# Layer-0 operand buffers folded in place, with a deeper VectorE product ring and re-placed GpSimd steps and gathers

A Trainium2 kernel in raw Bass, reviewed for correctness before it was run.

## The reference

~~~python
import numpy as np
import jax
import jax.numpy as jnp
def _softmax(x, axis=-1):
    return jax.nn.softmax(x, axis=axis)
def _gelu(x):
    return jax.nn.gelu(x, approximate=True)
def _silu(x):
    return jax.nn.silu(x)
def _sigmoid(x):
    return jax.nn.sigmoid(x)
def _layernorm(x, axis=-1, eps=1e-05):
    m = jnp.mean(x, axis=axis, keepdims=True)
    v = jnp.var(x, axis=axis, keepdims=True)
    return (x - m) / jnp.sqrt(v + eps)
def _scatter_add(tgt, idx, src, axis=0):
    return tgt.at[idx].add(src)
def _segment_sum(src, seg, n):
    return jax.ops.segment_sum(src, seg, n)
kernel_name = 'mk_dlrm_tower_d1_rec_r8_22454a'
def setup_inputs(seed: int=0):
    np.random.seed(seed)
    _w = jnp.asarray
    def _rec_inputs():
        import jax
        import jax.numpy as jnp
        _tk = jax.random.key(seed)
        dense_ctx = jax.random.normal(jax.random.fold_in(_tk, 190), (1024, 16), jnp.float32)
        ids = jnp.stack([jax.random.randint(jax.random.fold_in(_tk, 200 + f), (1024,), 0, v, jnp.int32) for f, v in enumerate([12500, 125000, 12500, 12500, 1000, 1250, 1250, 1250, 125000, 1250, 1250, 1250, 1000, 1000, 12500, 1000, 1000, 125000, 1000, 1000, 12500, 12500, 1250, 1250, 1000, 12500, 125000, 12500, 12500, 1000, 1000, 125000])], axis=1)
        tbl_0 = 0.05 * jax.random.normal(jax.random.fold_in(_tk, 500 + 0), (12500, 16), jnp.float32)
        tbl_1 = 0.05 * jax.random.normal(jax.random.fold_in(_tk, 500 + 1), (125000, 16), jnp.float32)
        tbl_2 = 0.05 * jax.random.normal(jax.random.fold_in(_tk, 500 + 2), (12500, 16), jnp.float32)
        tbl_3 = 0.05 * jax.random.normal(jax.random.fold_in(_tk, 500 + 3), (12500, 16), jnp.float32)
        tbl_4 = 0.05 * jax.random.normal(jax.random.fold_in(_tk, 500 + 4), (1000, 16), jnp.float32)
        tbl_5 = 0.05 * jax.random.normal(jax.random.fold_in(_tk, 500 + 5), (1250, 16), jnp.float32)
        tbl_6 = 0.05 * jax.random.normal(jax.random.fold_in(_tk, 500 + 6), (1250, 16), jnp.float32)
        tbl_7 = 0.05 * jax.random.normal(jax.random.fold_in(_tk, 500 + 7), (1250, 16), jnp.float32)
        tbl_8 = 0.05 * jax.random.normal(jax.random.fold_in(_tk, 500 + 8), (125000, 16), jnp.float32)
        tbl_9 = 0.05 * jax.random.normal(jax.random.fold_in(_tk, 500 + 9), (1250, 16), jnp.float32)
        tbl_10 = 0.05 * jax.random.normal(jax.random.fold_in(_tk, 500 + 10), (1250, 16), jnp.float32)
        tbl_11 = 0.05 * jax.random.normal(jax.random.fold_in(_tk, 500 + 11), (1250, 16), jnp.float32)
        tbl_12 = 0.05 * jax.random.normal(jax.random.fold_in(_tk, 500 + 12), (1000, 16), jnp.float32)
        tbl_13 = 0.05 * jax.random.normal(jax.random.fold_in(_tk, 500 + 13), (1000, 16), jnp.float32)
        tbl_14 = 0.05 * jax.random.normal(jax.random.fold_in(_tk, 500 + 14), (12500, 16), jnp.float32)
        tbl_15 = 0.05 * jax.random.normal(jax.random.fold_in(_tk, 500 + 15), (1000, 16), jnp.float32)
        tbl_16 = 0.05 * jax.random.normal(jax.random.fold_in(_tk, 500 + 16), (1000, 16), jnp.float32)
        tbl_17 = 0.05 * jax.random.normal(jax.random.fold_in(_tk, 500 + 17), (125000, 16), jnp.float32)
        tbl_18 = 0.05 * jax.random.normal(jax.random.fold_in(_tk, 500 + 18), (1000, 16), jnp.float32)
        tbl_19 = 0.05 * jax.random.normal(jax.random.fold_in(_tk, 500 + 19), (1000, 16), jnp.float32)
        tbl_20 = 0.05 * jax.random.normal(jax.random.fold_in(_tk, 500 + 20), (12500, 16), jnp.float32)
        tbl_21 = 0.05 * jax.random.normal(jax.random.fold_in(_tk, 500 + 21), (12500, 16), jnp.float32)
        tbl_22 = 0.05 * jax.random.normal(jax.random.fold_in(_tk, 500 + 22), (1250, 16), jnp.float32)
        tbl_23 = 0.05 * jax.random.normal(jax.random.fold_in(_tk, 500 + 23), (1250, 16), jnp.float32)
        tbl_24 = 0.05 * jax.random.normal(jax.random.fold_in(_tk, 500 + 24), (1000, 16), jnp.float32)
        tbl_25 = 0.05 * jax.random.normal(jax.random.fold_in(_tk, 500 + 25), (12500, 16), jnp.float32)
        tbl_26 = 0.05 * jax.random.normal(jax.random.fold_in(_tk, 500 + 26), (125000, 16), jnp.float32)
        tbl_27 = 0.05 * jax.random.normal(jax.random.fold_in(_tk, 500 + 27), (12500, 16), jnp.float32)
        tbl_28 = 0.05 * jax.random.normal(jax.random.fold_in(_tk, 500 + 28), (12500, 16), jnp.float32)
        tbl_29 = 0.05 * jax.random.normal(jax.random.fold_in(_tk, 500 + 29), (1000, 16), jnp.float32)
        tbl_30 = 0.05 * jax.random.normal(jax.random.fold_in(_tk, 500 + 30), (1000, 16), jnp.float32)
        tbl_31 = 0.05 * jax.random.normal(jax.random.fold_in(_tk, 500 + 31), (125000, 16), jnp.float32)
        _rk = jax.random.fold_in(_tk, 7)
        W_top1 = 0.0693375 * jax.random.normal(jax.random.fold_in(_tk, 801), (208, 512), jnp.float32)
        W_top2 = 0.0441942 * jax.random.normal(jax.random.fold_in(_tk, 802), (512, 256), jnp.float32)
        W_top3 = 0.0625 * jax.random.normal(jax.random.fold_in(_tk, 803), (256, 1), jnp.float32)
        b_top1 = jnp.zeros((512,), jnp.float32)
        b_top2 = jnp.zeros((256,), jnp.float32)
        return (dense_ctx, ids, tbl_0, tbl_1, tbl_2, tbl_3, tbl_4, tbl_5, tbl_6, tbl_7, tbl_8, tbl_9, tbl_10, tbl_11, tbl_12, tbl_13, tbl_14, tbl_15, tbl_16, tbl_17, tbl_18, tbl_19, tbl_20, tbl_21, tbl_22, tbl_23, tbl_24, tbl_25, tbl_26, tbl_27, tbl_28, tbl_29, tbl_30, tbl_31, W_top1, b_top1, W_top2, b_top2, W_top3)
    dense_ctx, ids, tbl_0, tbl_1, tbl_2, tbl_3, tbl_4, tbl_5, tbl_6, tbl_7, tbl_8, tbl_9, tbl_10, tbl_11, tbl_12, tbl_13, tbl_14, tbl_15, tbl_16, tbl_17, tbl_18, tbl_19, tbl_20, tbl_21, tbl_22, tbl_23, tbl_24, tbl_25, tbl_26, tbl_27, tbl_28, tbl_29, tbl_30, tbl_31, W_top1, b_top1, W_top2, b_top2, W_top3 = _rec_inputs()
    def _L0_rec_setup():
        import jax, jax.numpy as jnp
        import numpy as np
        B, M, D = (2048, 32, 16)
        LAYERS = [64, 64, 64]
        key = jax.random.key(seed)
        ks = jax.random.split(key, 4)
        inp = {'embeddings': jax.random.normal(ks[0], (B, M, D), dtype=jnp.float32)}
        hk_1 = M
        for i, hk in enumerate(LAYERS):
            scale = (2.0 / (M * hk_1 + hk)) ** 0.5
            inp[f'W{i}'] = jax.random.normal(ks[i + 1], (M, hk_1, hk), dtype=jnp.float32) * scale
            hk_1 = hk
        return inp
    _L0_rec_all = _L0_rec_setup()
    _L0_rec_in = {k: v for k, v in _L0_rec_all.items() if k in ('W0', 'W1', 'W2')}
    del _L0_rec_all
    return {'dense_ctx': dense_ctx, 'ids': ids, 'tbl_0': tbl_0, 'tbl_1': tbl_1, 'tbl_2': tbl_2, 'tbl_3': tbl_3, 'tbl_4': tbl_4, 'tbl_5': tbl_5, 'tbl_6': tbl_6, 'tbl_7': tbl_7, 'tbl_8': tbl_8, 'tbl_9': tbl_9, 'tbl_10': tbl_10, 'tbl_11': tbl_11, 'tbl_12': tbl_12, 'tbl_13': tbl_13, 'tbl_14': tbl_14, 'tbl_15': tbl_15, 'tbl_16': tbl_16, 'tbl_17': tbl_17, 'tbl_18': tbl_18, 'tbl_19': tbl_19, 'tbl_20': tbl_20, 'tbl_21': tbl_21, 'tbl_22': tbl_22, 'tbl_23': tbl_23, 'tbl_24': tbl_24, 'tbl_25': tbl_25, 'tbl_26': tbl_26, 'tbl_27': tbl_27, 'tbl_28': tbl_28, 'tbl_29': tbl_29, 'tbl_30': tbl_30, 'tbl_31': tbl_31, 'W_top1': W_top1, 'b_top1': b_top1, 'W_top2': W_top2, 'b_top2': b_top2, 'W_top3': W_top3, 'L0_rec_W0': _L0_rec_in['W0'], 'L0_rec_W1': _L0_rec_in['W1'], 'L0_rec_W2': _L0_rec_in['W2']}
def reference(dense_ctx, ids, tbl_0, tbl_1, tbl_2, tbl_3, tbl_4, tbl_5, tbl_6, tbl_7, tbl_8, tbl_9, tbl_10, tbl_11, tbl_12, tbl_13, tbl_14, tbl_15, tbl_16, tbl_17, tbl_18, tbl_19, tbl_20, tbl_21, tbl_22, tbl_23, tbl_24, tbl_25, tbl_26, tbl_27, tbl_28, tbl_29, tbl_30, tbl_31, W_top1, b_top1, W_top2, b_top2, W_top3, L0_rec_W0, L0_rec_W1, L0_rec_W2):
    import jax
    import jax.numpy as jnp
    def _L0_rec_ref(embeddings, W0, W1, W2):
        import jax, jax.numpy as jnp
        import numpy as np
        B, M, D = (2048, 32, 16)
        LAYERS = [64, 64, 64]
        x0 = embeddings
        xk = x0
        outs = []
        for W in (W0, W1, W2):
            xk = jax.nn.relu(jnp.einsum('bmd,bhd,mhk->bkd', x0, xk, W))
            outs.append(jnp.sum(xk, axis=2))
        return jnp.concatenate(outs, axis=1)
    e = jnp.stack([tbl_0[ids[:, 0]], tbl_1[ids[:, 1]], tbl_2[ids[:, 2]], tbl_3[ids[:, 3]], tbl_4[ids[:, 4]], tbl_5[ids[:, 5]], tbl_6[ids[:, 6]], tbl_7[ids[:, 7]], tbl_8[ids[:, 8]], tbl_9[ids[:, 9]], tbl_10[ids[:, 10]], tbl_11[ids[:, 11]], tbl_12[ids[:, 12]], tbl_13[ids[:, 13]], tbl_14[ids[:, 14]], tbl_15[ids[:, 15]], tbl_16[ids[:, 16]], tbl_17[ids[:, 17]], tbl_18[ids[:, 18]], tbl_19[ids[:, 19]], tbl_20[ids[:, 20]], tbl_21[ids[:, 21]], tbl_22[ids[:, 22]], tbl_23[ids[:, 23]], tbl_24[ids[:, 24]], tbl_25[ids[:, 25]], tbl_26[ids[:, 26]], tbl_27[ids[:, 27]], tbl_28[ids[:, 28]], tbl_29[ids[:, 29]], tbl_30[ids[:, 30]], tbl_31[ids[:, 31]]], axis=1)
    z = _L0_rec_ref(e, L0_rec_W0, L0_rec_W1, L0_rec_W2)
    z = z.reshape(z.shape[0], -1)
    h = jnp.concatenate([z, dense_ctx], axis=1)
    h = jnp.maximum(h @ W_top1 + b_top1, 0.0)
    h = jnp.maximum(h @ W_top2 + b_top2, 0.0)
    y = h @ W_top3
    return y
_drawn_inputs = setup_inputs
def setup_inputs(seed=0):
    import zlib
    import numpy as np
    out = dict(_drawn_inputs(seed))
    spreads = {'b_top1': (0.0, 2.0), 'b_top2': (0.0, 0.8)}
    factors = {'tbl_0': 8.0,
     'tbl_1': 8.0,
     'tbl_2': 8.0,
     'tbl_3': 8.0,
     'tbl_4': 8.0,
     'tbl_5': 8.0,
     'tbl_6': 8.0,
     'tbl_7': 8.0,
     'tbl_8': 8.0,
     'tbl_9': 8.0,
     'tbl_10': 8.0,
     'tbl_11': 8.0,
     'tbl_12': 8.0,
     'tbl_13': 8.0,
     'tbl_14': 8.0,
     'tbl_15': 8.0,
     'tbl_16': 8.0,
     'tbl_17': 8.0,
     'tbl_18': 8.0,
     'tbl_19': 8.0,
     'tbl_20': 8.0,
     'tbl_21': 8.0,
     'tbl_22': 8.0,
     'tbl_23': 8.0,
     'tbl_24': 8.0,
     'tbl_25': 8.0,
     'tbl_26': 8.0,
     'tbl_27': 8.0,
     'tbl_28': 8.0,
     'tbl_29': 8.0,
     'tbl_30': 8.0,
     'tbl_31': 8.0,
     'L0_rec_W0': 3.465,
     'L0_rec_W1': 8.0,
     'L0_rec_W2': 8.0,
     'dense_ctx': 7.3}
    for name, (base, spread) in spreads.items():
        noise = np.random.default_rng([zlib.crc32(name.encode()), seed]).standard_normal(out[name].shape)
        drawn = base * np.exp(spread * noise) if base else spread * noise
        out[name] = jnp.asarray(drawn.astype(out[name].dtype))
    for name, factor in factors.items():
        out[name] = (out[name] * factor).astype(out[name].dtype)
    return out
~~~

## The kernel before

This version passed the check below.

~~~python
from contextlib import ExitStack
import concourse.bass as bass
from concourse import mybir
F32 = mybir.dt.float32
I32 = mybir.dt.int32
ALU = mybir.AluOpType
ACT = mybir.ActivationFunctionType
AX_X = mybir.AxisListType.X
P = 128
BATCH = 1024
FIELDS = 32
DIM = 16
HK = 64
LAYERS = 3
TILES = BATCH // P
PAIRS = 2 * TILES
D_CHUNK = 4
CHUNK = D_CHUNK * P
WIDE = 2 * CHUNK
ROWS = FIELDS * DIM
STEPS = FIELDS // 2
Q = P // FIELDS
SHIFT_TILES = 4
WRAP = Q * SHIFT_TILES
ROW_TILES = ROWS // P
POOL_STEPS = {(0, 1): (4, 9, 14), (0, 2): (5, 10, 14), (1, 1): (4, 9, 14), (1, 2): (3, 6, 9, 12, 15)}
POOL_STEPS_FIRST = {(0, 1): (), (0, 2): (), (1, 1): (7, 15), (1, 2): (5, 11)}
PHASES = tuple(POOL_STEPS)
DVE_RING, POOL_RING = 5, 2
GATHERED_AFTER = {(0, 1): (4, 4, 4), (0, 2): (2, 3, 3), (1, 1): (4, 4, 4), (1, 2): (0, 0, 0, 0, 0)}
L0_EARLY = {10: (0,), 12: (1,)}
L0_LATE = (2, 3)
BLOCK = 4
FIRST_STEP = {1: 0, 2: 2 * BLOCK}
H1, H2 = 512, 256
HALF = 512
REST = HK + DIM
MLP_LOADS = 16 * 6
def pool_steps(it, h, layer):
    first = isinstance(it, int) and it == 0
    return (POOL_STEPS_FIRST if first else POOL_STEPS)[h, layer]
def dve_steps(it, h, layer):
    return tuple(t for t in range(STEPS) if t not in pool_steps(it, h, layer))
def in_tile(steps, it, h, layer):
    return sum(len(steps(it, *phase)) for phase in PHASES[:PHASES.index((h, layer))])
def made_before(steps, it, h, layer):
    whole = [sum(len(steps(i, *phase)) for phase in PHASES) for i in (0, 1)]
    if isinstance(it, int) and it == 0:
        return in_tile(steps, it, h, layer)
    return whole[1] * (it - 1) + (whole[0] + in_tile(steps, it, h, layer))
assert sum(map(sum, GATHERED_AFTER.values())) == FIELDS
for _ring, _steps in ((DVE_RING, dve_steps), (POOL_RING, pool_steps)):
    assert all(sum(len(_steps(i, *phase)) for phase in PHASES) % _ring == 0 for i in (0, 1))
def cin_tower(nc, dense_ctx, ids, tables, w_top1, b_top1, w_top2, b_top2, w_top3,
              w0_ab, w0_ba, w0_diag, w1, w2, ident, out):
    with ExitStack() as ctx:
        def sb(name, shape, dt=F32):
            return ctx.enter_context(nc.sbuf_tensor(name, shape, dt))
        def psum(name, shape):
            return ctx.enter_context(nc.psum_tensor(name, shape, F32))
        def sem(name):
            return ctx.enter_context(nc.semaphore(name))
        x0_rows = nc.dram_tensor("x0_rows", (TILES * (FIELDS + WRAP), DIM * P), F32, kind="Internal").ap()
        x0_wide = sb("x0_wide", [P, 6, BLOCK * WIDE])
        dve_ring = sb("dve_ring", [P, DVE_RING, WIDE])
        pool_ring = sb("pool_ring", [P, POOL_RING, WIDE])
        l0_ring = sb("l0_ring", [P, SHIFT_TILES, WIDE])
        gathered = sb("gathered", [P, ROWS])
        x0_t = sb("x0_t", [P, ROW_TILES, P])
        x0_rot = sb("x0_rot", [P, WIDE])
        x0_shift = sb("x0_shift", [P, SHIFT_TILES, WIDE])
        squares = sb("squares", [FIELDS, WIDE])
        x_sb = [sb(f"x_sb{l}", [P, WIDE]) for l in range(2)]
        layer_out = sb("layer_out", [P, LAYERS, 2, CHUNK])
        z_half = sb("z_half", [P, P])
        z_low = sb("z_low", [HK, P])
        features = sb("features", [P, 2, BATCH])
        w0_sb = sb("w0_sb", [P, SHIFT_TILES, HK])
        w0d_sb = sb("w0d_sb", [FIELDS, HK])
        w_sb = [sb(f"w_sb{l}", [P, STEPS, HK]) for l in (1, 2)]
        ident_sb = sb("ident_sb", [P, P])
        idx = sb("idx", [P, TILES, FIELDS], I32)
        acc = [psum(f"acc{i}", [P, CHUNK]) for i in range(2)]
        x_ps = [psum(f"x_ps{l}", [P, WIDE]) for l in range(2)]
        x0_rot_ps = psum("x0_rot_ps", [P, WIDE])
        gathered1 = pool_ring[:, 0, 0:ROWS]
        w0b_sb = pool_ring[:, 1, 0:SHIFT_TILES * HK].rearrange("p (t k) -> p t k", k=HK)
        dense = pool_ring[:, 1, CHUNK:CHUNK + TILES * DIM].rearrange("p (t f) -> p t f", f=DIM)
        free0 = x0_wide[:, 0:2, :].rearrange("p a n -> p (a n)")
        free1 = x0_wide[:, 2:4, :].rearrange("p a n -> p (a n)")
        taken = [0]
        def mlp(n, rows=P):
            taken[0] += n
            return free0[0:rows, taken[0] - n:taken[0]]
        wt1 = mlp(2 * H1).rearrange("p (c j) -> p c j", c=2)
        wt2 = mlp(H1 // P * H2).rearrange("p (c j) -> p c j", j=H2)
        wt3 = mlp(H2 // P)
        b1 = mlp(H1 // P)
        b2 = mlp(H2 // P)
        y_sb = mlp(BATCH, 1)
        h1 = free1[:, 0:H1 // P * BATCH].rearrange("p (c n) -> p c n", n=BATCH)
        h2 = free1[:, H1 // P * BATCH:(H1 + H2) // P * BATCH].rearrange("p (c n) -> p c n", n=BATCH)
        weights = sem("weights")
        weights_b = sem("weights_b")
        w0_added = sem("w0_added")
        idx_loaded = sem("idx_loaded")
        idx_moved = sem("idx_moved")
        first_gathered = [sem(f"first_gathered{j}") for j in range(ROW_TILES)]
        tile1_gathered = sem("tile1_gathered")
        rows_gathered = sem("rows_gathered")
        turned_made = sem("turned_made")
        x0_t_made = sem("x0_t_made")
        x0_staged = sem("x0_staged")
        rot_loaded = sem("rot_loaded")
        shift_loaded = sem("shift_loaded")
        rot_ps_made = sem("rot_ps_made")
        squares_made = sem("squares_made")
        x0_loaded = [sem(f"x0_loaded{i}") for i in range(6)]
        l0_made = sem("l0_made")
        l0_used = sem("l0_used")
        dve_made = sem("dve_made")
        dve_used = sem("dve_used")
        pool_made = sem("pool_made")
        pool_used = sem("pool_used")
        layer_done = [sem(f"layer_done{l}") for l in range(LAYERS)]
        x_ps_made = [sem(f"x_ps_made{l}") for l in range(2)]
        x_sb_made = [sem(f"x_sb_made{l}") for l in range(2)]
        layer_out_made = sem("layer_out_made")
        z_half_made = sem("z_half_made")
        z_low_made = sem("z_low_made")
        z_made = sem("z_made")
        dense_loaded = sem("dense_loaded")
        mlp_loaded = sem("mlp_loaded")
        dense_turned = sem("dense_turned")
        dense_made = sem("dense_made")
        mlp_done = sem("mlp_done")
        h1_made = sem("h1_made")
        h2_made = sem("h2_made")
        y_made = sem("y_made")
        y_written = sem("y_written")
        def out_count(layer, p):
            if layer == 0:
                return 1 if isinstance(p, int) and p == 0 else 3 * p
            if isinstance(p, int) and p == PAIRS - 1:
                return 3 * p + (2 if layer == 1 else 3)
            return 3 * p + (2 if layer == 1 else 4)
        def block_slot(h, block):
            return 2 * h + block if block < 2 else 2 + block
        def block_loads(it, h, block):
            return 32 * (it + 1) if block < 2 else 32 * (2 * it + h + 1)
        def staged(tile):
            first = 16 * (ROW_TILES + WRAP * DIM // P)
            return first + 32 * tile
        def rows_of(tile):
            return x0_rows[bass.ts(tile, FIELDS + WRAP), :]
        def turned(j):
            first = j % 2 * CHUNK + j // 2 * P
            return x0_rot_ps[:, first:first + P]
        def step_at(layer, t):
            return (FIRST_STEP[layer] + t) % STEPS
        def x0_step(h, layer, t):
            t = step_at(layer, t)
            return x0_wide[:, block_slot(h, t // BLOCK), (t % BLOCK) * WIDE:(t % BLOCK + 1) * WIDE]
        def iterations(eng, body):
            body(0)
            with eng.Fori(1, TILES - 2) as it:
                body(it)
            body(TILES - 2)
            body(TILES - 1)
        def there(it, ahead):
            return not isinstance(it, int) or it + ahead < TILES
        block = ctx.enter_context(nc.Block())
        @block.sync
        def _(sp):
            def stage(tile, parts):
                rows = rows_of(tile).rearrange("f (d b) -> (f d) b", b=P).rearrange("(j p) b -> p j b", p=P)
                for first, src in ((0, parts), (ROW_TILES, [j for j in parts if j < WRAP * DIM // P])):
                    if src:
                        dst = rows[:, first + src[0]:first + src[-1] + 1, :]
                        sp.dma_start(dst, x0_t[:, src[0]:src[-1] + 1, :]).then_inc(x0_staged, 16)
            def load_block(tile, h, blk):
                slot = block_slot(h, blk)
                rows = rows_of(tile)[2 * BLOCK * blk:2 * BLOCK * (blk + 1), h * WIDE:(h + 1) * WIDE]
                rows = rows.rearrange("(t a) n -> a t n", a=2)
                for a in range(2):
                    dst = x0_wide[a * HK:(a + 1) * HK, slot, :].rearrange("p (t n) -> p t n", n=WIDE)
                    src = rows[a].unsqueeze(0).broadcast_to([HK, BLOCK, WIDE])
                    sp.dma_start(dst, src).then_inc(x0_loaded[slot], 16)
            def load_rot(tile, h):
                for q in range(Q):
                    rows = rows_of(tile)[q:q + FIELDS, h * WIDE:(h + 1) * WIDE]
                    sp.dma_start(x0_rot[q * FIELDS:(q + 1) * FIELDS, :], rows).then_inc(rot_loaded, 16)
            def load_shift(tile, h):
                for q in range(Q):
                    rows = rows_of(tile)[Q:, h * WIDE:(h + 1) * WIDE]
                    row = rows.ap[0][0]
                    src = bass.AP(rows.tensor, rows.offset, [[row, FIELDS], [Q * row, SHIFT_TILES], list(rows.ap[1])])
                    sp.dma_start(x0_shift[q * FIELDS:(q + 1) * FIELDS, :, :], src).then_inc(shift_loaded, 16)
            def block_read(it, h, blk):
                last = (BLOCK * blk - FIRST_STEP[2]) % STEPS + BLOCK
                def through(steps):
                    return made_before(steps, it, h, 2) + sum(t < last for t in steps(it, h, 2))
                sp.wait_ge(dve_made, through(dve_steps))
                sp.nop(nofuse=True)
                if not isinstance(it, int) or through(pool_steps) > 0:
                    sp.wait_ge(pool_made, through(pool_steps))
            def load_operands(tile, h, p):
                if h == 0:
                    sp.wait_ge(x0_staged, staged(tile))
                    sp.nop(nofuse=True)
                sp.wait_ge(squares_made, p + 2)
                sp.nop(nofuse=True)
                load_rot(tile, h)
                sp.wait_ge(l0_made, SHIFT_TILES * (p + 2))
                sp.nop(nofuse=True)
                load_shift(tile, h)
            sp.dma_start(idx[:], ids.rearrange("(t p) f -> p t f", p=P)).then_inc(idx_loaded, 16)
            sp.dma_start(dense, dense_ctx.rearrange("(t p) f -> p t f", p=P)).then_inc(dense_loaded, 16)
            sp.dma_start(ident_sb[:], ident).then_inc(weights, 16)
            sp.dma_start(w0_sb[:], w0_ab).then_inc(weights, 16)
            sp.dma_start(w0d_sb[:], w0_diag).then_inc(weights, 16)
            sp.dma_start(w_sb[0][:], w1.rearrange("m h k -> (m h) k").rearrange("(t p) k -> p t k", p=P)).then_inc(weights, 16)
            sp.dma_start(w_sb[1][:], w2.rearrange("m h k -> (m h) k").rearrange("(t p) k -> p t k", p=P)).then_inc(weights, 16)
            sp.dma_start(w0b_sb[:], w0_ba).then_inc(weights_b, 16)
            for j in range(ROW_TILES):
                sp.wait_ge(x0_t_made, j + 1)
                stage(0, [j])
                sp.wait_ge(x0_staged, 16 * (j + 1 + min(j + 1, WRAP * DIM // P)))
                if j < ROW_TILES - 1:
                    load_block(0, 0, j)
            load_rot(0, 0)
            load_shift(0, 0)
            load_block(0, 0, ROW_TILES - 1)
            sp.wait_ge(squares_made, 1)
            load_rot(0, 1)
            sp.wait_ge(l0_made, SHIFT_TILES)
            load_shift(0, 1)
            load_block(0, 1, 0)
            load_block(0, 1, 1)
            def body(it):
                for h in range(2):
                    p = 2 * it + h
                    start = h == 0 and isinstance(it, int) and it == 0
                    if not start and there(it, 1):
                        load_operands(it + 1, h, p)
                    for blk in (2, 3):
                        if h == 0 or there(it, 1):
                            block_read(it, h, blk)
                            load_block(it + h, 1 - h, blk)
                        if blk == 2 and (start or h == 1 and there(it, 2)):
                            sp.wait_ge(x0_t_made, ROW_TILES + it + h + 1)
                            stage(it + h + 1, list(range(ROW_TILES)))
                    if start:
                        load_operands(it + 1, h, p)
                    if there(it, 1):
                        for blk in (0, 1):
                            block_read(it, h, blk)
                            load_block(it + 1, h, blk)
            iterations(sp, body)
            block_read(TILES - 1, 0, 1)
            sp.dma_start(wt1[:, 0, :], w_top1[0:P, :]).then_inc(mlp_loaded, 16)
            sp.dma_start(wt1[0:REST, 1, :], w_top1[P:, :]).then_inc(mlp_loaded, 16)
            sp.dma_start(wt2, w_top2.rearrange("(c p) j -> p c j", p=P)).then_inc(mlp_loaded, 16)
            sp.dma_start(wt3, w_top3).then_inc(mlp_loaded, 16)
            sp.dma_start(b1, b_top1).then_inc(mlp_loaded, 16)
            sp.dma_start(b2, b_top2).then_inc(mlp_loaded, 16)
            sp.wait_ge(y_made, BATCH // HALF)
            sp.dma_start(out.rearrange("n a -> a n"), y_sb).then_inc(y_written, 16)
            sp.wait_ge(y_written, 16)
        @block.gpsimd
        def _(pool):
            def gather(slot, fields, into=gathered):
                for f in fields:
                    pool.indirect_dma_start(
                        into[:, f * DIM:(f + 1) * DIM], None, tables[f],
                        bass.IndirectOffsetOnAxis(ap=idx[:, slot, f:f + 1], axis=0)).then_inc(
                            (first_gathered[f * DIM // P], tile1_gathered, rows_gathered)[slot], 16)
            def phase(it, h, layer):
                p = 2 * it + h
                first = isinstance(it, int) and it == 0
                field = sum(sum(GATHERED_AFTER[phase]) for phase in PHASES[:PHASES.index((h, layer))])
                for i, t in enumerate(pool_steps(it, h, layer)):
                    n = made_before(pool_steps, it, h, layer) + i
                    if i == 0:
                        pool.wait_ge(x_sb_made[layer - 1], 4 * p + 4)
                    if first and i == 0:
                        pool.wait_ge(turned_made, 2 * ROW_TILES)
                    if layer == 1:
                        pool.wait_ge(x0_loaded[block_slot(h, t // BLOCK)], block_loads(it, h, t // BLOCK))
                    if not isinstance(n, int) or n >= POOL_RING:
                        pool.wait_ge(pool_used, n - POOL_RING + 1)
                    slot = (in_tile(pool_steps, it, h, layer) + i) % POOL_RING
                    nc.gpsimd.tensor_tensor(pool_ring[:, slot, :], x0_step(h, layer, t), x_sb[layer - 1][:],
                                            ALU.mult).then_inc(pool_made, 1)
                    if not first and there(it, 2):
                        if field == 0:
                            pool.wait_ge(rows_gathered, 16 * FIELDS * it)
                            nc.gpsimd.tensor_copy(idx[:, 2:3, :], idx[:, bass.ds(it + 2, 1), :]).then_inc(idx_moved, 1)
                            pool.wait_ge(idx_moved, it)
                            pool.wait_ge(turned_made, ROW_TILES * (it + 2))
                            pool.nop(nofuse=True)
                        gather(2, range(field, field + GATHERED_AFTER[h, layer][i]))
                        field += GATHERED_AFTER[h, layer][i]
            pool.wait_ge(idx_loaded, 16)
            gather(0, range(FIELDS))
            pool.wait_ge(w0_added, Q)
            gather(1, range(FIELDS), into=gathered1)
            pool.wait_ge(turned_made, ROW_TILES)
            gather(2, range(FIELDS))
            def body(it):
                for h, layer in PHASES:
                    phase(it, h, layer)
            iterations(pool, body)
        @block.scalar
        def _(act):
            def take_turned(tile):
                act.wait_ge(turned_made, ROW_TILES * (tile + 1))
                act.wait_ge(x0_staged, staged(tile - 1))
                rows = x0_rot_ps[:].rearrange("p (k s b) -> p s k b", k=2, b=P)[:, 0:ROW_TILES // 2]
                nc.scalar.copy(x0_t[:].rearrange("p (s k) b -> p s k b", k=2), rows).then_inc(x0_t_made, 1)
            def take_x0(p):
                act.wait_ge(rot_loaded, 16 * Q * (p + 1))
                if not isinstance(p, int) or p > 0:
                    act.wait_ge(l0_made, SHIFT_TILES * p)
                    act.wait_ge(layer_done[0], p)
                nc.scalar.copy(x0_rot_ps[:], x0_rot[:]).then_inc(rot_ps_made, 1)
                nc.scalar.activation(squares[:], x0_rot[0:FIELDS, :], ACT.Square).then_inc(squares_made, 1)
            def finish(layer, p, h, tile):
                a = acc[h]
                act.wait_ge(layer_done[layer], p + 1)
                if layer < 2:
                    for c in range(2):
                        for half in range(2):
                            nc.scalar.activation(x_ps[layer][half * HK:(half + 1) * HK, c * CHUNK:(c + 1) * CHUNK],
                                                 a[c * HK:(c + 1) * HK, :], ACT.Relu).then_inc(x_ps_made[layer], 1)
                if not isinstance(tile, int) or tile > 0:
                    act.wait_ge(z_half_made, LAYERS * (tile - 1) + (layer + 1))
                nc.scalar.activation(layer_out[:, layer, h, :], a[:], ACT.Relu).then_inc(layer_out_made, 1)
                if layer < 2:
                    act.wait_ge(layer_out_made, out_count(layer, p))
                    for c in range(2):
                        for half in range(2):
                            nc.scalar.copy(x_sb[layer][half * HK:(half + 1) * HK, c * CHUNK:(c + 1) * CHUNK],
                                           layer_out[c * HK:(c + 1) * HK, layer, h, :]).then_inc(x_sb_made[layer], 1)
            def lower(layer, tile):
                act.wait_ge(z_half_made, LAYERS * tile + (layer + 1))
                if not isinstance(tile, int) or tile + layer > 0:
                    act.wait_ge(z_made, LAYERS * tile + layer)
                nc.scalar.copy(z_low[:], z_half[HK:P, :]).then_inc(z_low_made, 1)
            act.wait_ge(dense_turned, 1)
            for c in range(2):
                nc.scalar.copy(features[HK:REST, 1, c * CHUNK:(c + 1) * CHUNK],
                               x0_rot_ps[0:DIM, c * CHUNK:(c + 1) * CHUNK]).then_inc(dense_made, 1)
            for j in range(ROW_TILES):
                act.wait_ge(turned_made, j + 1)
                nc.scalar.copy(x0_t[:, j, :], turned(j)).then_inc(x0_t_made, 1)
            take_x0(0)
            finish(0, 0, 0, 0)
            def body(it):
                for h in range(2):
                    p = 2 * it + h
                    if h == 0 or there(it, 1):
                        take_x0(p + 1)
                    finish(1, p, h, it)
                    if h == 1:
                        lower(0, it)
                    elif not (isinstance(it, int) and it == 0):
                        lower(2, it - 1)
                    if h == 0:
                        finish(0, p + 1, 1, it)
                    elif there(it, 1):
                        finish(0, p + 1, 0, it + 1)
                    if h == 1 and there(it, 2) or h == 0 and isinstance(it, int) and it == 0:
                        take_turned(it + h + 1)
                    if h == 1:
                        lower(1, it)
                    finish(2, p, h, it)
            iterations(act, body)
            lower(2, TILES - 1)
            done = 0
            for width, bias, dst, made in ((H1, b1, h1, h1_made), (H2, b2, h2, h2_made)):
                for n in range(BATCH // HALF):
                    for j in range(width // P):
                        bank = x_ps[done % 4 // 2][:, done % 2 * CHUNK:(done % 2 + 1) * CHUNK]
                        done += 1
                        act.wait_ge(mlp_done, done)
                        nc.scalar.activation(dst[:, j, n * HALF:(n + 1) * HALF], bank, ACT.Relu,
                                             bias=bias[:, j:j + 1]).then_inc(made, 1)
            for n in range(BATCH // HALF):
                done += 1
                act.wait_ge(mlp_done, done)
                nc.scalar.copy(y_sb[:, n * HALF:(n + 1) * HALF], acc[n][32 * n:32 * n + 1, :]).then_inc(y_made, 1)
        @block.vector
        def _(dve):
            def products(it, h, layer, between):
                p = 2 * it + h
                steps = dve_steps(it, h, layer)
                for i, t in enumerate(steps):
                    n = made_before(dve_steps, it, h, layer) + i
                    if i == 0:
                        dve.wait_ge(x_ps_made[layer - 1], 4 * p + 4)
                    if layer == 1 and (i == 0 or t // BLOCK > steps[i - 1] // BLOCK):
                        dve.wait_ge(x0_loaded[block_slot(h, t // BLOCK)], block_loads(it, h, t // BLOCK))
                    if not isinstance(n, int) or n >= DVE_RING:
                        dve.wait_ge(dve_used, n - DVE_RING + 1)
                    slot = (in_tile(dve_steps, it, h, layer) + i) % DVE_RING
                    nc.vector.tensor_tensor(dve_ring[:, slot, :], x0_step(h, layer, t), x_ps[layer - 1][:],
                                            ALU.mult).then_inc(dve_made, 1)
                    if i + 1 in between:
                        between[i + 1]()
            def sum_over_d(layer, tile):
                dve.wait_ge(layer_out_made, out_count(layer, 2 * tile + 1))
                if not isinstance(tile, int) or tile + layer > 0:
                    dve.wait_ge(z_low_made, LAYERS * tile + layer)
                    dve.wait_ge(z_made, LAYERS * tile + layer)
                nc.vector.tensor_reduce(z_half[:],
                                        layer_out[:, layer].rearrange("p h (d b) -> p b (h d)", b=P),
                                        AX_X, ALU.add).then_inc(z_half_made, 1)
            def join_chunks(layer, tile):
                rows = slice(HK, P) if layer == 1 else slice(0, HK)
                dve.wait_ge(z_low_made, LAYERS * tile + (layer + 1))
                nc.vector.tensor_tensor(features[rows, layer // 2, bass.ts(tile, P)], z_half[0:HK, :],
                                        z_low[:], ALU.add).then_inc(z_made, 1)
            def l0_products(p, tiles):
                for t in tiles:
                    if t == 0:
                        dve.wait_ge(rot_ps_made, p + 1)
                        dve.wait_ge(shift_loaded, 16 * Q * (p + 1))
                    if not isinstance(p, int) or p > 0:
                        dve.wait_ge(l0_used, SHIFT_TILES * (p - 1) + (t + 1))
                    nc.vector.tensor_tensor(l0_ring[:, t, :], x0_shift[:, t, :], x0_rot_ps[:],
                                            ALU.mult).then_inc(l0_made, 1)
            dve.wait_ge(weights, 80)
            dve.wait_ge(weights_b, 16)
            nc.vector.tensor_tensor(w0_sb[:, 0:SHIFT_TILES - 1, :], w0_sb[:, 0:SHIFT_TILES - 1, :],
                                    w0b_sb[:, 0:SHIFT_TILES - 1, :], ALU.add).then_inc(w0_added, 1)
            for q in range(1, Q):
                rows = slice(q * FIELDS, (q + 1) * FIELDS)
                nc.vector.tensor_tensor(w0_sb[rows, SHIFT_TILES - 1, :], w0_sb[rows, SHIFT_TILES - 1, :],
                                        w0b_sb[rows, SHIFT_TILES - 1, :], ALU.add).then_inc(w0_added, 1)
            l0_products(0, range(SHIFT_TILES))
            def body(it):
                first = isinstance(it, int) and it == 0
                for h in range(2):
                    p = 2 * it + h
                    ahead = h == 0 or there(it, 1)
                    products(it, h, 1, {i: lambda tiles=tiles: l0_products(p + 1, tiles)
                                        for i, tiles in L0_EARLY.items()} if ahead else {})
                    if h == 1:
                        sum_over_d(0, it)
                    elif not first:
                        sum_over_d(2, it - 1)
                    if ahead:
                        l0_products(p + 1, L0_LATE)
                    if h == 1:
                        products(it, h, 2, {3: lambda: join_chunks(0, it), 6: lambda: sum_over_d(1, it),
                                            10: lambda: join_chunks(1, it)})
                    else:
                        products(it, h, 2, {} if first else {3: lambda: join_chunks(2, it - 1)})
            iterations(dve, body)
            sum_over_d(2, TILES - 1)
            join_chunks(2, TILES - 1)
        @block.tensor
        def _(pe):
            def turn(j, rows=gathered):
                nc.tensor.transpose(turned(j), rows[:, j * P:(j + 1) * P],
                                    ident_sb[:]).then_inc(turned_made, 1)
            def turn_tile(tile, p):
                start = isinstance(tile, int) and tile == 1
                pe.wait_ge(tile1_gathered if start else rows_gathered, 16 * FIELDS * (1 if start else tile - 1))
                pe.wait_ge(l0_made, SHIFT_TILES * (p + 2))
                for j in range(ROW_TILES):
                    turn(j, gathered1 if start else gathered)
            def layer0(p, h):
                if not isinstance(p, int) or p > 1:
                    pe.wait_ge(layer_out_made, 3 * p - 2)
                for t in range(SHIFT_TILES):
                    pe.wait_ge(l0_made, SHIFT_TILES * p + t + 1)
                    for c in range(2):
                        last = nc.tensor.matmul(acc[h][c * HK:(c + 1) * HK, :], w0_sb[:, t, :],
                                                l0_ring[:, t, c * CHUNK:(c + 1) * CHUNK], start=(t == 0), stop=False)
                    last.then_inc(l0_used, 1)
                pe.wait_ge(squares_made, p + 1)
                for c in range(2):
                    last = nc.tensor.matmul(acc[h][c * HK:(c + 1) * HK, :], w0d_sb[:],
                                            squares[:, c * CHUNK:(c + 1) * CHUNK], start=False, stop=True)
                last.then_inc(layer_done[0], 1)
            def contract(it, h, layer, between):
                p = 2 * it + h
                pe.wait_ge(layer_out_made, out_count(layer - 1, p))
                i_dve = i_pool = 0
                for t in range(STEPS):
                    if t in pool_steps(it, h, layer):
                        pe.wait_ge(pool_made, made_before(pool_steps, it, h, layer) + i_pool + 1)
                        tile = pool_ring[:, (in_tile(pool_steps, it, h, layer) + i_pool) % POOL_RING, :]
                        used = pool_used
                        i_pool += 1
                    else:
                        pe.wait_ge(dve_made, made_before(dve_steps, it, h, layer) + i_dve + 1)
                        tile = dve_ring[:, (in_tile(dve_steps, it, h, layer) + i_dve) % DVE_RING, :]
                        used = dve_used
                        i_dve += 1
                    for c in range(2):
                        last = nc.tensor.matmul(acc[h][c * HK:(c + 1) * HK, :], w_sb[layer - 1][:, step_at(layer, t), :],
                                                tile[:, c * CHUNK:(c + 1) * CHUNK],
                                                start=(t == 0), stop=(t == STEPS - 1))
                    last.then_inc(used, 1)
                    if t == STEPS - 1:
                        n = (i_pool if used is pool_used else i_dve)
                        steps = pool_steps if used is pool_used else dve_steps
                        pe.wait_ge(used, made_before(steps, it, h, layer) + n)
                        pe.sem_inc(layer_done[layer], 1)
                    if t in between:
                        between[t]()
            pe.wait_ge(dense_loaded, 16)
            pe.wait_ge(weights, 80)
            for t in range(TILES):
                last = nc.tensor.matmul(x0_rot_ps[0:DIM, t * P:(t + 1) * P],
                                        dense[:, t, :], ident_sb[:], start=True, stop=True)
            last.then_inc(dense_turned, 1)
            pe.wait_ge(dense_made, 2)
            for j in range(ROW_TILES):
                pe.wait_ge(first_gathered[j], 16 * FIELDS // ROW_TILES)
                if j >= 2:
                    pe.wait_ge(x0_t_made, j - 1)
                turn(j)
            pe.wait_ge(w0_added, Q)
            layer0(0, 0)
            def body(it):
                for h in range(2):
                    p = 2 * it + h
                    ahead = h == 0 or there(it, 1)
                    contract(it, h, 1, {})
                    if ahead:
                        layer0(p + 1, 1 - h)
                    turns = h == 1 and there(it, 2) or h == 0 and isinstance(it, int) and it == 0
                    contract(it, h, 2, {3: lambda: turn_tile(it + h + 1, p)} if turns else {})
            iterations(pe, body)
            pe.wait_ge(mlp_loaded, MLP_LOADS)
            done = 0
            for n in range(BATCH // HALF):
                cols = slice(n * HALF, (n + 1) * HALF)
                pe.wait_ge(z_made, LAYERS * HALF // P * (n + 1))
                for j in range(H1 // P):
                    out_cols = slice(j * P, (j + 1) * P)
                    bank = x_ps[done % 4 // 2][:, done % 2 * CHUNK:(done % 2 + 1) * CHUNK]
                    if done >= 4:
                        pe.wait_ge(h1_made, done - 3)
                    nc.tensor.matmul(bank, wt1[:, 0, out_cols], features[:, 0, cols], start=True, stop=False)
                    nc.tensor.matmul(bank, wt1[0:REST, 1, out_cols], features[0:REST, 1, cols],
                                     start=False, stop=True).then_inc(mlp_done, 1)
                    done += 1
            for n in range(BATCH // HALF):
                cols = slice(n * HALF, (n + 1) * HALF)
                pe.wait_ge(h1_made, H1 // P * (n + 1) if n else 8 - 4)
                for j in range(H2 // P):
                    bank = x_ps[done % 4 // 2][:, done % 2 * CHUNK:(done % 2 + 1) * CHUNK]
                    if done - 3 <= 8:
                        pe.wait_ge(h1_made, done - 3)
                    for c in range(H1 // P):
                        last = nc.tensor.matmul(bank, wt2[:, c, j * P:(j + 1) * P], h1[:, c, cols],
                                                start=(c == 0), stop=(c == H1 // P - 1))
                    last.then_inc(mlp_done, 1)
                    done += 1
            pe.wait_ge(h2_made, H2 // P * BATCH // HALF)
            for c in range(H2 // P):
                for n in range(BATCH // HALF):
                    last = nc.tensor.matmul(acc[n][32 * n:32 * n + 1, :], wt3[:, c:c + 1],
                                            h2[:, c, n * HALF:(n + 1) * HALF],
                                            start=(c == 0), stop=(c == H2 // P - 1))
                    if c == H2 // P - 1:
                        last.then_inc(mlp_done, 1)
def kernel(**inputs):
    import numpy as np
    import concourse.bacc as bacc
    from concourse.bass_utils import run_bass_kernel_spmd
    w0 = np.asarray(inputs["L0_rec_W0"])
    q, m, t = np.meshgrid(np.arange(Q), np.arange(FIELDS), np.arange(SHIFT_TILES), indexing="ij")
    a = ((m + q) % FIELDS).reshape(P, SHIFT_TILES)
    b = ((m + Q * (t + 1)) % FIELDS).reshape(P, SHIFT_TILES)
    arrays = {"w0_ab": w0[a, b], "w0_ba": w0[b, a], "w0_diag": w0[np.arange(FIELDS), np.arange(FIELDS)],
              "ident": np.eye(P, dtype=np.float32)}
    for name in ("b_top1", "b_top2", "W_top3"):
        arrays[name] = np.asarray(inputs[name]).reshape(-1, P).T
    for name in ["dense_ctx", "ids", "W_top1", "W_top2", "L0_rec_W1", "L0_rec_W2"] + \
            [f"tbl_{f}" for f in range(FIELDS)]:
        arrays[name] = np.asarray(inputs[name])
    nc = bacc.Bacc("TRN2", target_bir_lowering=False, num_devices=1)
    ap, feed = {}, {}
    for name, value in arrays.items():
        feed[f"in_{name}"] = np.ascontiguousarray(value)
        ap[name] = nc.dram_tensor(f"in_{name}", value.shape, mybir.dt.from_np(value.dtype), kind="ExternalInput").ap()
    out = nc.dram_tensor("out_y", (BATCH, 1), F32, kind="ExternalOutput").ap()
    cin_tower(nc, ap["dense_ctx"], ap["ids"], [ap[f"tbl_{f}"] for f in range(FIELDS)], ap["W_top1"], ap["b_top1"],
              ap["W_top2"], ap["b_top2"], ap["W_top3"], ap["w0_ab"], ap["w0_ba"], ap["w0_diag"],
              ap["L0_rec_W1"], ap["L0_rec_W2"], ap["ident"], out)
    result = run_bass_kernel_spmd(nc, [feed], core_ids=[0])
    return result.results[0]["out_y"]
~~~

## The change

The change removes two SBUF buffers: layer-0 products now overwrite `x0_shift`, and the squared rows overwrite the first 32 partitions of `x0_rot`. The freed 20 KiB per partition doubles `DVE_RING` from 5 to 10, so VectorE can run further ahead of TensorE. Because TensorE now reads both operand buffers directly, their reload waits on `layer_done[0]` instead of `squares_made` and `l0_made`. GpSimd's step positions, the gather split and the placement of layer-0 products between the other products are retuned to match.

~~~diff
--- before.py
+++ after.py
@@ -22,15 +22,15 @@
 Q = P // FIELDS
 SHIFT_TILES = 4
 WRAP = Q * SHIFT_TILES
 ROW_TILES = ROWS // P
-POOL_STEPS = {(0, 1): (4, 9, 14), (0, 2): (5, 10, 14), (1, 1): (4, 9, 14), (1, 2): (3, 6, 9, 12, 15)}
+POOL_STEPS = {(0, 1): (4, 9, 14), (0, 2): (5, 10, 15), (1, 1): (4, 9, 14), (1, 2): (4, 7, 10, 13, 15)}
 POOL_STEPS_FIRST = {(0, 1): (), (0, 2): (), (1, 1): (7, 15), (1, 2): (5, 11)}
 PHASES = tuple(POOL_STEPS)
-DVE_RING, POOL_RING = 5, 2
-GATHERED_AFTER = {(0, 1): (4, 4, 4), (0, 2): (2, 3, 3), (1, 1): (4, 4, 4), (1, 2): (0, 0, 0, 0, 0)}
-L0_EARLY = {10: (0,), 12: (1,)}
-L0_LATE = (2, 3)
+DVE_RING, POOL_RING = 10, 2
+GATHERED_AFTER = {(0, 1): (3, 3, 6), (0, 2): (2, 2, 4), (1, 1): (3, 3, 6), (1, 2): (0, 0, 0, 0, 0)}
+L0_EARLY = {12: (0,)}
+L0_LATE = (1, 2, 3)
 BLOCK = 4
 FIRST_STEP = {1: 0, 2: 2 * BLOCK}
 H1, H2 = 512, 256
 HALF = 512
@@ -63,14 +63,13 @@
         x0_rows = nc.dram_tensor("x0_rows", (TILES * (FIELDS + WRAP), DIM * P), F32, kind="Internal").ap()
         x0_wide = sb("x0_wide", [P, 6, BLOCK * WIDE])
         dve_ring = sb("dve_ring", [P, DVE_RING, WIDE])
         pool_ring = sb("pool_ring", [P, POOL_RING, WIDE])
-        l0_ring = sb("l0_ring", [P, SHIFT_TILES, WIDE])
         gathered = sb("gathered", [P, ROWS])
         x0_t = sb("x0_t", [P, ROW_TILES, P])
         x0_rot = sb("x0_rot", [P, WIDE])
+        squares = x0_rot[0:FIELDS, :]
         x0_shift = sb("x0_shift", [P, SHIFT_TILES, WIDE])
-        squares = sb("squares", [FIELDS, WIDE])
         x_sb = [sb(f"x_sb{l}", [P, WIDE]) for l in range(2)]
         layer_out = sb("layer_out", [P, LAYERS, 2, CHUNK])
         z_half = sb("z_half", [P, P])
         z_low = sb("z_low", [HK, P])
@@ -116,9 +115,8 @@
         rot_ps_made = sem("rot_ps_made")
         squares_made = sem("squares_made")
         x0_loaded = [sem(f"x0_loaded{i}") for i in range(6)]
         l0_made = sem("l0_made")
-        l0_used = sem("l0_used")
         dve_made = sem("dve_made")
         dve_used = sem("dve_used")
         pool_made = sem("pool_made")
         pool_used = sem("pool_used")
@@ -207,13 +205,11 @@
             def load_operands(tile, h, p):
                 if h == 0:
                     sp.wait_ge(x0_staged, staged(tile))
                     sp.nop(nofuse=True)
-                sp.wait_ge(squares_made, p + 2)
+                sp.wait_ge(layer_done[0], p + 2)
                 sp.nop(nofuse=True)
                 load_rot(tile, h)
-                sp.wait_ge(l0_made, SHIFT_TILES * (p + 2))
-                sp.nop(nofuse=True)
                 load_shift(tile, h)
             sp.dma_start(idx[:], ids.rearrange("(t p) f -> p t f", p=P)).then_inc(idx_loaded, 16)
             sp.dma_start(dense, dense_ctx.rearrange("(t p) f -> p t f", p=P)).then_inc(dense_loaded, 16)
             sp.dma_start(ident_sb[:], ident).then_inc(weights, 16)
@@ -230,11 +226,10 @@
                     load_block(0, 0, j)
             load_rot(0, 0)
             load_shift(0, 0)
             load_block(0, 0, ROW_TILES - 1)
-            sp.wait_ge(squares_made, 1)
+            sp.wait_ge(layer_done[0], 1)
             load_rot(0, 1)
-            sp.wait_ge(l0_made, SHIFT_TILES)
             load_shift(0, 1)
             load_block(0, 1, 0)
             load_block(0, 1, 1)
             def body(it):
@@ -321,11 +316,11 @@
             def take_x0(p):
                 act.wait_ge(rot_loaded, 16 * Q * (p + 1))
                 if not isinstance(p, int) or p > 0:
                     act.wait_ge(l0_made, SHIFT_TILES * p)
-                    act.wait_ge(layer_done[0], p)
                 nc.scalar.copy(x0_rot_ps[:], x0_rot[:]).then_inc(rot_ps_made, 1)
-                nc.scalar.activation(squares[:], x0_rot[0:FIELDS, :], ACT.Square).then_inc(squares_made, 1)
+                act.wait_ge(rot_ps_made, p + 1)
+                nc.scalar.activation(squares, squares, ACT.Square).then_inc(squares_made, 1)
             def finish(layer, p, h, tile):
                 a = acc[h]
                 act.wait_ge(layer_done[layer], p + 1)
                 if layer < 2:
@@ -425,11 +420,9 @@
                 for t in tiles:
                     if t == 0:
                         dve.wait_ge(rot_ps_made, p + 1)
                         dve.wait_ge(shift_loaded, 16 * Q * (p + 1))
-                    if not isinstance(p, int) or p > 0:
-                        dve.wait_ge(l0_used, SHIFT_TILES * (p - 1) + (t + 1))
-                    nc.vector.tensor_tensor(l0_ring[:, t, :], x0_shift[:, t, :], x0_rot_ps[:],
+                    nc.vector.tensor_tensor(x0_shift[:, t, :], x0_shift[:, t, :], x0_rot_ps[:],
                                             ALU.mult).then_inc(l0_made, 1)
             dve.wait_ge(weights, 80)
             dve.wait_ge(weights_b, 16)
             nc.vector.tensor_tensor(w0_sb[:, 0:SHIFT_TILES - 1, :], w0_sb[:, 0:SHIFT_TILES - 1, :],
@@ -476,11 +469,10 @@
                     pe.wait_ge(layer_out_made, 3 * p - 2)
                 for t in range(SHIFT_TILES):
                     pe.wait_ge(l0_made, SHIFT_TILES * p + t + 1)
                     for c in range(2):
-                        last = nc.tensor.matmul(acc[h][c * HK:(c + 1) * HK, :], w0_sb[:, t, :],
-                                                l0_ring[:, t, c * CHUNK:(c + 1) * CHUNK], start=(t == 0), stop=False)
-                    last.then_inc(l0_used, 1)
+                        nc.tensor.matmul(acc[h][c * HK:(c + 1) * HK, :], w0_sb[:, t, :],
+                                                x0_shift[:, t, c * CHUNK:(c + 1) * CHUNK], start=(t == 0), stop=False)
                 pe.wait_ge(squares_made, p + 1)
                 for c in range(2):
                     last = nc.tensor.matmul(acc[h][c * HK:(c + 1) * HK, :], w0d_sb[:],
                                             squares[:, c * CHUNK:(c + 1) * CHUNK], start=False, stop=True)
~~~

## The check

The check is the build for the chip, then a run in the instruction-level simulator with its race detector on. The run must end, and the outputs must be finite and agree with the reference within bounds. The ways it can end:

A. it passes
B. a data race: two accesses to the same memory (SBUF, PSUM or DRAM) that nothing orders, a PSUM bank conflict among them
C. a semaphore race: a wait that different increments can meet, or an increment or clear that is not ordered with a wait and can change what the wait sees
D. deadlock or hang: instructions wait on each other for ever, whether the build finds the cycle, the simulator stops, or the run times out
E. NaN or inf turns up in an output or on the way
F. wrong values: finite, but they differ from the reference by more than the check allows
G. a read of memory that was never written or still holds another tile's data, or an access out of bounds
H. the build refuses the kernel: no space, an operand or instruction that the hardware rules do not allow, or a check of the builder such as low-precision accumulation
I. the chip stops the program with an error

## The review, before the run

**`x0_shift` in place (least trusted).** The DMA writes it, VectorE multiplies it in place, TensorE reads it, and the next DMA overwrites it.
- VectorE waits `shift_loaded` at `16 * Q * (p + 1)` when t == 0. It runs t = 0..3 in order, so `L0_EARLY`/`L0_LATE` as (0) and (1,2,3) still cover each tile once.
- TensorE waits `l0_made` at `SHIFT_TILES * p + t + 1` for every t.
- The reload of pair p+2 waits `layer_done[0] >= p + 2`. The last matmul of `layer0(p+1)` posts that, after all four shift tiles and the squares. The PSUM page of the Trainium skill says matmuls complete in program order, so dropping `l0_used` loses nothing.
- The first reload, pair 1, waits `layer_done[0] >= 1`.

**`x0_rot` and `squares`.** ACT copies all of `x0_rot` to `x0_rot_ps`, waits `rot_ps_made >= p + 1`, then squares partitions 0–31. That closes the write-after-read on its own engine. VectorE uses only the PSUM copy, so the unsquared values survive. TensorE waits `squares_made >= p + 1`. The reload follows `layer_done[0]`, which carries the ACT accesses through TensorE's wait. Dropping `layer_done[0] >= p` from `take_x0` is safe: `rot_loaded` for pair p already follows it.

**Completion counts.** Rot and shift loads of pair q start only after `layer0(q-1)`. Its chain includes ACT's wait on `rot_loaded` and VectorE's wait on `shift_loaded` for q-1. No two rounds can mix in one semaphore.

**Deadlock.**
- SP at half p blocks on `layer0(p+1)`. That needs `contract(it, h, 1)` and the rot/shift of pair p+1.
- Those operands were issued one half earlier. Blocks 0/1 of (it, h) come from the previous tile, and blocks 2/3 from the previous half, so nothing needed sits behind the wait.
- In tile 0, `load_operands(1, 0, 0)` follows `stage(1)`. That needs `take_turned(1)`, hence `turn_tile(1, 0)` at t = 3 of the layer-2 contraction and `l0_made >= 8`. All of it uses prologue loads and pair 1.
- VectorE blocks after product 12 for `rot_ps_made p+2`. ACT does `take_x0(p+1)` first in that half.

**Rings.**
- VectorE makes 60 products in tile 0 and 50 in each later one, both multiples of 10.
- GpSimd makes 4 and 14, both multiples of 2.
- `in_tile % ring` therefore agrees with the global n, and the wait `n - DVE_RING + 1` protects the slot.
- Phases (0,1) and (1,1) have at least 13 VectorE steps, so key 12 fires. Phase (1,2) has 11, so `join_chunks` at 10 fires.

**Running further ahead.** `x_ps`, `x_sb` and `x0_rot_ps` do not rely on ring depth.
- `finish(0, p+1)` follows `layer0(p+1)`, after TensorE consumed all layer-1 products of pair p.
- `take_x0(p+2)` sits after `take_turned` on ACT.
- `turn_tile` still waits `l0_made` at `4 * (p + 2)`.

**GpSimd steps.** In layer 2, (5,10,15) maps to steps 13, 2, 7, and (4,7,10,13,15) maps to 12, 15, 2, 5, 7. Block 0 has no direct GpSimd wait. `x_sb_made[1]` follows layer 1, for which VectorE waited on that block. `block_read` derives its counts from the same tables. A last step on GpSimd is handled by the `used is pool_used` branch.

**Gathers.** 12 + 8 + 12 + 0 = 32. The `field == 0` branch fires only at the first step of (0,1). All gathers are issued by the end of (1,1), before TensorE needs them at t = 3 of (1,2).

**Space.** +20 KiB for the ring, -16 KiB `l0_ring`, -4 KiB `squares`. The total is 212736 bytes per partition against about 208 KiB, the same as before.

**Shapes and numerics.** `squares` stays a 32-partition operand at partition 0 beside `w0d_sb`. The fp32 arithmetic is the same, and every byte of `x0_shift` and `x0_rot` is loaded before use. No reference to `l0_ring` or `l0_used` remains.

**PSUM.** Eight banks as before; no new concurrent pair.

Chances: A 92%, B 3%, C 1%, D 2%, E 0.3%, F 0.7%, G 0.3%, H 0.5%, I 0.2%.

Forecast: A.

## The result

The version passed the check.

## An earlier try

An earlier version of this change failed with a data race:

~~~text
RaceCondition: Single-core race (core 0)
WRITE(x0_rot) without proper synchronization with prior op READ(x0_rot) which is Activation instruction #7, but this WRITE is only synchronized with Activation instructions through #6.
Prior Instruction I-1088 : ACT TensorCopy wait:S[rot_loaded]>=64 out=[dt.float32@x0_rot_ps_set:[[1024, 128], [1, 1024]]] in=[dt.float32@x0_rot_set:[[1024, 128], [1, 1024]]]  update:S[rot_ps_made]++1
Current Instruction I-1089 : ACT Activation out=[dt.float32@x0_rot_set:[[1024, 32], [1, 1024]]] in=[dt.float32@x0_rot_set:[[1024, 32], [1, 1024]], 0, 1, 0] func=ActivationFunctionType.Square  update:S[squares_made]++1
~~~

From that version to this one:

~~~diff
--- before.py
+++ after.py
@@ -318,6 +318,7 @@
                 if not isinstance(p, int) or p > 0:
                     act.wait_ge(l0_made, SHIFT_TILES * p)
                 nc.scalar.copy(x0_rot_ps[:], x0_rot[:]).then_inc(rot_ps_made, 1)
+                act.wait_ge(rot_ps_made, p + 1)
                 nc.scalar.activation(squares, squares, ACT.Square).then_inc(squares_made, 1)
             def finish(layer, p, h, tile):
                 a = acc[h]
~~~

## Which parts matter

Each of these was run through the same check:

- the change without its part at lines 211 to 236 (from `sp.wait_ge(squares_made, p + 2)`) of the kernel before: failed with a data race ("RaceCondition: Single-core race (core 0) / WRITE(x0_shift) without proper synchronization with prior op READ(x0_shift) which is PE instruction #13, but this WRITE is only synchronized with PE instructions through #12. The current op is SDMA packets on HWDGE queue of SP (qSPDynamicHW) engines 0,1,2,3,4,5,6,7,8,9,10,11,12,13,14,15 (#34 on engine 0). / Prior Instruction I-2276 :  PE Matmult wait:S[l0_made]>=1 out=[dt.float32@acc0_set:[[512, 64], [1, 512]]] in=[dt.float32@x0_shift_set:[[4096, 128], [1, 512]], dt.float32@w0_sb_set:[[256, 128], [1, 64]]] start")
- the change without its part at lines 325 to 327 (from `act.wait_ge(layer_done[0], p)`) of the kernel before: failed with a data race ("RaceCondition: Single-core race (core 0) / WRITE(x0_rot) without proper synchronization with prior op READ(x0_rot) which is Activation instruction #7, but this WRITE is only synchronized with Activation instructions through #6. / Prior Instruction I-1088 : ACT TensorCopy wait:S[rot_loaded]>=64 out=[dt.float32@x0_rot_ps_set:[[1024, 128], [1, 1024]]] in=[dt.float32@x0_rot_set:[[1024, 128], [1, 1024]]]  update:S[rot_ps_made]++1")

## Why

**In-place squares on `x0_rot`.** ACT reads all of `x0_rot` in the copy to `x0_rot_ps`, then writes its first 32 partitions.
- Both instructions are on one engine, yet program order is not enough. The line that orders them is `act.wait_ge(rot_ps_made, p + 1)`.
- The earlier try lacked only this line and failed with a race on `WRITE(x0_rot)`. Its copy waits `S[rot_loaded]>=64`, which is `16 * Q * (p + 1)` at p = 0, so the very first `take_x0` already races.
- The run with the old lines 325 to 327 put back, on top of the new alias, fails the same way. That run keeps `act.wait_ge(layer_done[0], p)`, but that wait is skipped at p = 0 and says nothing about the copy of the same pair.

VectorE never sees the squared rows, because `l0_products` reads `x0_rot_ps`, which holds the copy made before.

**Reloading `x0_shift`.** Before, TensorE read `l0_ring`, so `l0_made` was enough to free `x0_shift`. Now TensorE reads `x0_shift` itself, and the reload must wait for TensorE.
- `sp.wait_ge(layer_done[0], p + 2)` does this inside `load_operands`, and `sp.wait_ge(layer_done[0], 1)` does it in the prologue.
- The semaphore is raised by the last squares matmul of `layer0`, after all eight matmuls on `x0_shift`.
- With the old `squares_made` and `l0_made` waits put back, the run fails with a race on `WRITE(x0_shift)` against a TensorE read. That read waits `S[l0_made]>=1` and writes `acc0`, so it is p = 0, t = 0. `l0_made` showed that VectorE had finished, not that TensorE had read.

**Reloading `x0_rot`.** The same `layer_done[0]` wait covers the squares matmul. It also covers both ACT accesses, since TensorE waited `squares_made` at `p + 1` and ACT squares after its copy. A reload on `squares_made` alone would leave TensorE's read of `squares` unordered. This is read from the code; the run above stopped at `x0_shift` first.

**Waits removed.** Nothing writes `l0_ring` any more, so `l0_used` has no job. VectorE writes pair p only after `shift_loaded` for pair p, and from pair 1 on that load followed `layer_done[0]` of the earlier pair. The `layer_done[0]` wait in `take_x0` is implied in the same way through `rot_loaded`.

**Ring and steps.** VectorE makes 60 products in tile 0 and 50 in every later tile. Both divide by 10, so the slot from `in_tile` agrees with the count in `n - DVE_RING + 1`. A depth of 8 would divide neither, and the assert at the top of the file would stop the build. GpSimd makes 4 and 14, which suit a ring of 2. The gathers still add up to 32. SBUF use is unchanged: 20 KiB more for the ring, 16 KiB and 4 KiB less for the two buffers removed.

**Not settled.** The part at lines 211 to 236 was put back as a whole, so its waits were not separated: which of the two places, or which of `load_rot` and `load_shift`, would fail alone is not run. The ring depth, step tables, gather split and layer-0 placement were not run one by one; for them there is only the pass of the whole. No time was shown, so any gain is open.

## On a chip

No run on a chip is shown. The reload waits rest on the last matmul's increment standing for all earlier ones of the group; the TensorE page of the Trainium skill says matmuls start and end in program order, which supports this. Whether the changed timing of the rings and DMAs behaves the same on a chip rests on nothing shown.

## The review in hindsight

The forecast was right. Two steps decided it. For `x0_shift` the review followed the buffer to its new last reader, TensorE, and tied the reload to the last matmul of `layer0`. For `x0_rot` it noted that ACT "waits `rot_ps_made >= p + 1`, then squares partitions 0–31" and that this closes the write-after-read on ACT's own engine.

The runs with parts left out confirm both: each gives a race at one of these two buffers. The review named `x0_shift` as the least trusted place. The earlier try had failed at the other one, `x0_rot`, which the review put second and had closed by the line that mattered. A recount of the ring, gather and space figures agrees with the review; no run printed them. No real flaw stands out.

## What to carry to other kernels

When a buffer is folded into another, list the readers of the merged buffer again, on every engine, and check that each reload is ordered after all of them: a semaphore that used to mean "operand consumed" may now mean only "operand rewritten". For an in-place step that follows a read of the same buffer on the same engine, check that a wait orders it after that read; here the race detector did not accept program order on ACT. Check the first trip separately, since a guard such as `p > 0` can skip the wait that seems to cover it.
